# A change to a kernel

A Trainium2 kernel in raw Bass. Each change is traced through the code before it is run; then its result is given, and at the end why.

## The inputs

From the reference program:

~~~python
kernel_name = 'mk_seq_postln_d2_jaxref_r4_43b3ae'
~~~

The reference program's inputs, by name, type and shape:

~~~text
L0_attn_x: float32 [1, 4096, 512]
L0_attn_wq: float32 [512, 512]
L0_attn_wk: float32 [512, 512]
L0_attn_wv: float32 [512, 512]
L0_attn_wo: float32 [512, 512]
L0_attn_fq1_w: float32 [32, 32]
L0_attn_fq1_b: float32 [32]
L0_attn_fq2_w: float32 [32, 32]
L0_attn_fq2_b: float32 [32]
L0_attn_fk1_w: float32 [32, 32]
L0_attn_fk1_b: float32 [32]
L0_attn_fk2_w: float32 [32, 32]
L0_attn_fk2_b: float32 [32]
L0_attn_norm_w: float32 [32]
L0_ffn_w_gating: float32 [2, 512, 2048]
L0_ffn_w_linear: float32 [2048, 512]
L1_attn_Wq: float32 [512, 128]
L1_attn_bq: float32 [128]
L1_attn_Wk: float32 [512, 128]
L1_attn_bk: float32 [128]
L1_attn_Wv: float32 [512, 128]
L1_attn_bv: float32 [128]
L1_attn_Wo: float32 [128, 512]
L1_attn_bo: float32 [512]
L1_ffn_W_base: float32 [512, 512]
L1_ffn_b_base: float32 [512]
L1_ffn_A_s: float32 [512, 16]
L1_ffn_B_s: float32 [16, 512]
L1_ffn_A_r: float32 [6, 512, 16]
L1_ffn_B_r: float32 [6, 16, 512]
L1_ffn_W_router: float32 [512, 6]
L1_ffn_b_router: float32 [6]
~~~

## The kernel

This version passes the check below. Parts that the changes do not touch are left out, as marked.

~~~python
from contextlib import ExitStack
import numpy as np
import concourse.bass as bass
from concourse import mybir
F32 = mybir.dt.float32
F32R = mybir.dt.float32r
BF16 = mybir.dt.bfloat16
FP8 = mybir.dt.float8e4
U8 = mybir.dt.uint8
ALU = mybir.AluOpType
ACT = mybir.ActivationFunctionType
AX_X = mybir.AxisListType.X
P = 128
T, D = 4096, 512
BT = 512
NB = T // BT
CH = BT // P
DC = D // P
H, DK = 16, 32
G = P // DK
HID = 2048
HC = HID // P
E, R = 6, 16
EPS = 1e-5
NEG = -1e30
GELU_CUBE = 0.044677734375
GELU_SCALE = 0.796875
class Steps:
    def __init__(self, sem, names, ahead=2):
        self.sem, self.names, self.ahead, self.next = sem, list(names), ahead, 0
        self.index = {n: k + 1 for k, n in enumerate(self.names)}
        assert len(self.index) == len(self.names)
    def credit(self):
        return self.sem, self.ahead * len(self.names)
    def done(self, *name):
        assert self.names[self.next] == name, (self.names[self.next], name)
        self.next = (self.next + 1) % len(self.names)
        return self.sem, 1
    def at(self, block, *name, back=0):
        return self.sem, (block + (self.ahead - back)) * len(self.names) + self.index[name]
class Banks:
    def __init__(self, jobs):
        self.jobs = {j[0]: k for k, j in enumerate(jobs)}
        self.list = jobs
    def bank(self, *name):
        return self.list[self.jobs[name]][1]
    def free(self, *name):
        k = self.jobs[name]
        mine = [j for j, x in enumerate(self.list) if x[1] == self.list[k][1]]
        where = mine.index(k)
        before, back = (mine[where - 1], 0) if where else (mine[-1], 1)
        steps, step = self.list[before][2]
        return steps, step, back
def wait_for(eng, block, *needs):
    last = {}
    for steps, name, *back in needs:
        back = back[0] if back else 0
        place = -back * len(steps.names) + steps.index[name]
        if id(steps) not in last or last[id(steps)][0] < place:
            last[id(steps)] = (place, steps, name, back)
    for _, steps, name, back in last.values():
        eng.wait_ge(*steps.at(block, *name, back=back))
def merge(first, second, cost, lead=0):
    def places(side, jobs):
        total, at = sum(cost[j[0]] for j in jobs), 0.0
        for j in jobs:
            yield (at + cost[j[0]] / 2) / total, side, j
            at += cost[j[0]]
    start, first = [(0, j) for j in first[:lead]], first[lead:]
    return start + [(side, j) for _, side, j in sorted([*places(0, first), *places(1, second)], key=lambda x: x[0])]
def skewed_blocks(eng):
    yield "front", (0, None), (0, None)
    with eng.Fori(0, NB // 2 - 1) as i:
        for u in range(2):
            yield "both", (i * 2 + u + 1, i * 2 + u), (1 - u, u)
    yield "both", (NB - 1, NB - 2), (1, 0)
    yield "back", (None, NB - 1), (None, 1)
def attached(sequence, after):
    return [(side, step) for side, job in sequence for step in after.get(job, ())]
def blocks_loop(eng):
    with eng.Fori(0, NB // 2) as i:
        for parity in range(2):
            yield i * 2 + parity, parity
def split3(tensor, out, hi_w, lo_w, hi_x, lo_x, first, last):
    tensor.matmul(out, hi_w, hi_x, start=first, stop=False, skip_group_check=True)
    tensor.matmul(out, hi_w, lo_x, start=False, stop=False, skip_group_check=True)
    return tensor.matmul(out, lo_w, hi_x, start=False, stop=last, skip_group_check=True)
def as_f32(ap):
    return ap.bitcast(F32)
class Scope:
    def __init__(self, nc, stack):
        self.nc, self.stack = nc, stack
    def sb(self, name, shape, dt):
        return self.stack.enter_context(self.nc.sbuf_tensor(name, shape, dt))
    def sem(self, name):
        return self.stack.enter_context(self.nc.semaphore(name))
def stage_a(nc, a, bank, const, passed, w8g_dram, w8l_dram, x1_dram):
    ident = const["ident"]
    with ExitStack() as stack:
# ... lines 100 to 112 left out
        xh = s.sb("xh", [P, DC, BT], F32R)
# ... lines 114 to 116 left out
        tt = s.sb("tt", [P, 2, BT], F32)
        qf = s.sb("qf", [P, 2, DC, BT], F32)
        kf = s.sb("kf", [P, 2, DC, BT], F32)
        vv = s.sb("vv", [P, 2, CH, D], F32)
        kt = s.sb("kt", [P, 2, D], F32)
        sm = s.sb("sm", [P, 2, G, DC, P], F32)
        kv = s.sb("kv", [P, 2, G, P], F32)
        ms = s.sb("ms", [P, 2, H], F32)
        rms = s.sb("rms", [P, 2, H], F32)
        on = s.sb("on", [P, 2, D], F32)
        oh = s.sb("oh", [P, 2, DC, P], F32R)
        ol = s.sb("ol", [P, 2, DC, P], F32R)
        bs = s.sb("bs", [P, CH, 6], F32)
        mv = s.sb("mv", [P, CH, 2], F32)
        var = s.sb("var", [P, CH], F32)
        rstd = s.sb("rstd", [P, CH], F32)
        wst = s.sb("wst", [P, (HID + 2 * D) // 2], F32)
        wr8 = s.sb("wr8", [P, (HID + 2 * D) // 2], FP8)
        nat = [qf[:, 0, :, :], kf[:, 0, :, :], vv[:, 0, :, :], qf[:, 1, :, :]]
# ... lines 136 to 143 left out
        pro_pe = s.sem("a_pro_pe")
        pro_act = s.sem("a_pro_act")
        pro_dve = s.sem("a_pro_dve")
        chunks = range(CH)
        front = [("x", k) for k in range(DC)]
        front += [("q", 0), ("q", 1), ("q1", 0), ("q2", 0), ("q", 2), ("q1", 1), ("q2", 1), ("q", 3),
                  ("q1", 2), ("q2", 2), ("k", 0), ("q1", 3), ("q2", 3), ("k", 1), ("k1", 0), ("k2", 0),
                  ("k", 2), ("k1", 1), ("k2", 1), ("k", 3), ("k1", 2), ("k2", 2), ("v", 0), ("k1", 3),
                  ("k2", 3), ("v", 1), ("v", 2), ("v", 3)]
        back = [("kt", 0), ("s", 0, 0), ("s", 0, 1), ("st", 0), ("kt", 1), ("s", 1, 0), ("o", 0), ("s", 1, 1), ("st", 1),
                ("kt", 2), ("s", 2, 0), ("oT", 0), ("o", 1), ("s", 2, 1), ("st", 2), ("y", 0),
                ("kt", 3), ("s", 3, 0), ("oT", 1), ("o", 2), ("s", 3, 1), ("st", 3), ("y", 1),
                ("oT", 2), ("o", 3), ("y", 2), ("oT", 3), ("y", 3)]
        cost = {"x": 1, "q": 12, "k": 12, "v": 12, "q1": 3, "q2": 3, "k1": 3, "k2": 3,
                "kt": 1, "s": 8, "st": 4, "o": 12, "oT": 1, "y": 12}
        both = merge(front, back, cost)
        sequences = {"front": [(0, j) for j in front], "both": both, "back": [(1, j) for j in back]}
        dve_after = {("x", k): [("xl", k)] for k in range(DC)}
        act_after = {("x", k): [("xh", k)] for k in range(DC)}
        for kind in "qk":
            for m in range(DC):
                act_after[kind, m] = [(kind + "h", m)]
                dve_after[kind, m] = [(kind + "l", m)]
                act_after[kind + "1", m] = [("t" + kind, m)]
                dve_after[kind + "2", m] = [(kind + "f", m)]
        dve_after["q", 2] += [("w8", 0)]
        dve_after["k", 3] += [("w8", 1)]
        pool_after = {}
        for c in chunks:
            act_after["v", c] = [("v", c)]
            act_after["kt", c] = [("kt", c)]
            for h in range(2):
                dve_after["s", c, h] = [("sm", c, 2 * h), ("sm", c, 2 * h + 1)]
            act_after["o", c] = [("sq", c)]
            dve_after["o", c] = [("sum", c), ("eps", c)]
            pool_after["o", c] = [("rms", c)]
            dve_after["st", c] = [("kv", c)]
            act_after["oT", c] = [("oh", c)]
            dve_after["oT", c] = [("ol", c)]
            dve_after["y", c] = [("y", c), ("bs", c), ("ba", c), ("var", c)]
            pool_after["y", c] = [("rstd", c)]
        for c in chunks:
            before = back[back.index(("oT", c)) - 1]
            dve_after[before] = [("on", c)] + dve_after.get(before, [])
        for c in range(CH - 1):
# ... lines 189 to 191 left out
        def steps(name, after, ends=("", "")):
            return [Steps(s.sem(f"a_{name}_{half}"), [x for j in jobs for x in after.get(j, ()) if x[0] != "store"])
                    for half, jobs in (("front", front), ("back", back))]
        V, A, L = steps("dve", dve_after), steps("act", act_after), steps("pool", pool_after)[1]
        L = [None, L]
        M = [Steps(s.sem("a_pe_front"), front), Steps(s.sem("a_pe_back"), back)]
        fronts = {"x": (V[0], "xl"), "q": (V[0], "ql"), "k": (V[0], "kl"), "q1": (A[0], "tq"), "q2": (V[0], "qf"),
                  "k1": (A[0], "tk"), "k2": (V[0], "kf"), "v": (A[0], "v")}
        front_banks = Banks([(n, r % 2, (fronts[n[0]][0], (fronts[n[0]][1], *n[1:]))) for r, n in enumerate(front)])
        backs = {"kt": (A[1], "kt"), "o": (V[1], "on"), "st": (V[1], "kv"), "oT": (V[1], "ol"), "y": (V[1], "y")}
        jobs = []
        for n in back:
            if n[0] == "s":
                jobs += [((*n, j), 2 + j, (V[1], ("sm", n[1], 2 * n[2] + j))) for j in range(2)]
            else:
                where = {"kt": 7, "oT": 7, "y": 7, "st": 6, "o": 4 + n[1] % 2}[n[0]]
                jobs.append((n, where, (backs[n[0]][0], (backs[n[0]][1], *n[1:]))))
        back_banks = Banks(jobs)
        B = [front_banks, back_banks]
        with nc.Block() as block:
            @block.sync
            def _(sp):
                for n, w in enumerate(("wq", "wk", "wv", "wo")):
                    sp.dma_start(nat[n], a["L0_attn_" + w].rearrange("(t p) i -> p t i", p=P)).then_inc(w_in, 16)
                sp.dma_start(xin[:, :, :], a["x_blocks"][0]).then_inc(x_in, 16)
# ... lines 217 to 222 left out
                for g in range(G):
                    sp.dma_start(nw[DK * g:DK * (g + 1), :], a["L0_attn_norm_w"].rearrange("(d a) -> d a", a=1)).then_inc(small_in, 16)
                def front_loads(b, last=False, first=False):
                    for half in range(2):
                        wait_for(sp, b, (V[0], ("w8", 1), 1) if half == 0 else (V[0], ("w8", 0)))
# ... lines 228 to 247 left out
            def _(pool):
                nc.gpsimd.sem_inc(*L[1].credit())
                for part, (bf, b), _ in skewed_blocks(pool):
                    for side, (kind, *c) in attached(sequences[part], pool_after):
# ... lines 252 to 255 left out
                        elif kind == "rms":
                            c, = c
                            pool.wait_ge(*V[1].at(b, "eps", c))
                            nc.gpsimd.tensor_tensor(rms[:, c % 2, :], ms[:, c % 2, :], const["mhalf"][:, 0:H], ALU.pow).then_inc(*L[1].done("rms", c))
                        else:
                            c, = c
# ... lines 262 to 265 left out
            def _(dve):
# ... lines 267 to 269 left out
                nc.vector.memset(fqn[:, :, :], 0.0).then_inc(made, 1)
                nc.vector.memset(kv[:, 0, :, :], 0.0).then_inc(pro_dve, 1)
                dve.wait_ge(small_in, 16 * (2 * 4 * G + G))
                nc.vector.tensor_scalar(fqs[:, :], fqb[:, 0:1], float(DK) ** -0.5, None, ALU.mult).then_inc(pro_dve, 1)
                for g in range(4 * DC):
                    n, k = g // DC, g % DC
# ... lines 276 to 282 left out
                def step(side, name, b, u):
                    kind, c = name[0], name[1]
                    v, done = nc.vector, V[side].done(*name)
                    if kind in ("xl", "ql", "kl"):
                        wait_for(dve, b, (A[0], (kind[0] + "h", c)))
                        out, hi = (xl[:, c, :], xh[:, c, :]) if kind == "xl" else (pl[:, c % 2, :], ph[:, c % 2, :])
                        v.tensor_tensor(out, bank[B[0].bank(kind[0], c)][:, :], as_f32(hi), ALU.subtract).then_inc(*done)
                    elif kind == "w8":
                        dve.wait_ge(w8_in, b * 64 + (c + 1) * 32)
                        dve.wait_ge(w8_moved, b * 64 + (c + 1) * 32)
                        dve.sem_inc(passed[dve.engine])
                        v.tensor_copy(wr8[:, :], wst[:, :], saturate=True).then_inc(*done)
                    elif kind in ("qf", "kf"):
                        out, col = (qf, 1) if kind == "qf" else (kf, 3)
                        needs = [(A[0], ("t" + kind[0], c)), (M[0], (kind[0] + "2", c))]
                        if c == 0:
                            needs.append((M[1], ("o", CH - 1), 2))
                        wait_for(dve, b, *needs)
                        v.scalar_tensor_tensor(out[:, u, c, :], bank[B[0].bank(kind[0] + "2", c)][:, :], fqb[:, col:col + 1], tt[:, c % 2, :], ALU.add, ALU.mult).then_inc(*done)
                    elif kind == "sm":
                        j = name[2]
                        wait_for(dve, b, (M[1], ("s", c, j // 2)))
                        v.tensor_tensor(sm[:, c % 2, j, :, :], bank[2 + j % 2][:, :].rearrange("p (g q) -> p g q", g=DC), tri, ALU.mult).then_inc(*done)
                    elif kind == "kv":
                        wait_for(dve, b, (M[1], ("st", c)))
                        v.tensor_tensor(kv[:, (c + 1) % 2, :, :], bank[6][:, :].rearrange("p (g q) -> p g q", g=G), bdm, ALU.mult).then_inc(*done)
                    elif kind == "sum":
                        wait_for(dve, b, (A[1], ("sq", c)))
                        v.tensor_reduce(ms[:, c % 2, :], on[:, c % 2, :].rearrange("p (h d) -> p h d", h=H), AX_X, ALU.add).then_inc(*done)
                    elif kind == "eps":
                        wait_for(dve, b, (V[1], ("sum", c)))
                        v.tensor_scalar(ms[:, c % 2, :], ms[:, c % 2, :], 1.0 / DK, EPS, ALU.mult, ALU.add).then_inc(*done)
                    elif kind == "on":
                        wait_for(dve, b, (L[1], ("rms", c)))
                        v.tensor_tensor(on[:, c % 2, :].rearrange("p (h d) -> p h d", h=H), bank[4 + c % 2][:, :].rearrange("p (h d) -> p h d", h=H),
                                        rms[:, c % 2, :, None].broadcast_to([P, H, DK]), ALU.mult).then_inc(*done)
                    elif kind == "ol":
                        wait_for(dve, b, (A[1], ("oh", c)))
                        v.tensor_tensor(ol[:, c % 2, :, :].rearrange("p m t -> p (m t)"), bank[7][:, :], as_f32(oh[:, c % 2, :, :]).rearrange("p m t -> p (m t)"), ALU.subtract).then_inc(*done)
                    elif kind == "y":
                        wait_for(dve, b, (M[1], ("y", c)))
                        if c == 0:
                            dve.wait_ge(xr_in, b * 16 + 16)
                        v.tensor_tensor(xr[:, c, :], bank[7][:, :], xr[:, c, :], ALU.add).then_inc(*done)
                    elif kind == "bs":
                        wait_for(dve, b, (V[1], ("y", c)))
                        v.bn_stats(bs[:, c, :], xr[:, c, :]).then_inc(*done)
                    elif kind == "ba":
                        wait_for(dve, b, (V[1], ("bs", c)))
                        dve.sem_inc(passed[dve.engine])
                        v.bn_aggr(mv[:, c, :], bs[:, c, :]).then_inc(*done)
                    elif kind == "var":
                        wait_for(dve, b, (V[1], ("ba", c)))
                        v.tensor_scalar(var[:, c:c + 1], mv[:, c, 1:2], EPS, None, ALU.add).then_inc(*done)
                    else:
                        wait_for(dve, b, (L[1], ("rstd", c)))
                        v.tensor_scalar(xr[:, c, :], xr[:, c, :], mv[:, c, 0:1], rstd[:, c:c + 1], ALU.subtract, ALU.mult).then_inc(*done)
# ... lines 340 to 343 left out
            def _(act):
                for half in A:
                    nc.scalar.sem_inc(*half.credit())
                act.wait_ge(small_in, 16 * (2 * 4 * G + G))
                for g in range(4 * DC):
                    n, k = g // DC, g % DC
                    act.wait_ge(pro_pe, g + 1)
                    nc.scalar.activation(wh[:, n, k, :], bank[g % 8][:, :], ACT.Identity, scale=1.0 if n < 3 else nw[:, 0:1]).then_inc(pro_act, 1)
                act.wait_ge(pro_pe, 4 * DC + 1)
                nc.scalar.activation(fqh[:, :, :].rearrange("p n f -> p (n f)"), bank[0][:, :], ACT.Identity).then_inc(pro_act, 1)
                def step(side, name, b, u):
                    kind, c = name
                    job, func, kw = {"xh": "x", "qh": "q", "kh": "k", "tq": "q1", "tk": "k1", "v": "v", "kt": "kt", "sq": "o", "oh": "oT"}[kind], ACT.Identity, {}
                    needs = [(M[side], (job, c))]
                    if kind == "xh":
                        out = xh[:, c, :]
                    elif kind in ("qh", "kh"):
                        out = ph[:, c % 2, :]
                    elif kind == "tq":
                        out, kw = tt[:, c % 2, :], dict(bias=fqs[:, 0:1], scale=float(DK) ** -0.5)
                    elif kind == "tk":
                        out, kw = tt[:, c % 2, :], dict(bias=fqb[:, 2:3])
                    elif kind == "v":
                        out = vv[:, u, c, :]
                        if c == 0:
                            needs.append((M[1], ("o", CH - 1), 2))
                    elif kind == "kt":
                        out = kt[:, c % 2, :]
                    elif kind == "sq":
                        out, func = on[:, c % 2, :], ACT.Square
                    else:
                        out = oh[:, c % 2, :, :].rearrange("p m t -> p (m t)")
                    wait_for(act, b, *needs)
                    nc.scalar.activation(out, bank[B[side].bank(job, c)][:, :], func, **kw).then_inc(*A[side].done(*name))
                for part, blocks, parity in skewed_blocks(act):
                    for side, name in attached(sequences[part], act_after):
                        step(side, name, blocks[side], parity[side])
            @block.tensor
            def _(pe):
# ... lines 383 to 399 left out
                def job(side, name, b, u):
# ... lines 401 to 406 left out
                    if kind == "x":
                        wait_for(pe, b, free)
                        if m == 0:
                            pe.wait_ge(x_in, b * 16 + 16)
                        for c in chunks:
                            last = t.transpose(out[:, c * P:(c + 1) * P], xin[:, c, tokens], ident[:, :])
                    elif kind in ("q", "k"):
                        wait_for(pe, b, free, (V[0], ("xl", DC - 1)))
                        n = ("q", "k").index(kind)
                        for k in range(DC):
                            last = split3(t, out[:, :], wh[:, n, k, tokens], wl[:, n, k, tokens], xh[:, k, :], xl[:, k, :], k == 0, k == DC - 1)
                    elif kind in ("q1", "q2", "k1", "k2"):
                        wait_for(pe, b, free, (V[0], (kind[0] + "l", m)))
                        n = ("q1", "q2", "k1", "k2").index(kind)
                        last = split3(t, out[:, :], fqh[:, n, :], fql[:, n, :], ph[:, m % 2, :], pl[:, m % 2, :], True, True)
                    elif kind == "v":
                        wait_for(pe, b, free)
                        for k in range(DC):
                            last = split3(t, out[:, :], xh[:, k, tokens], xl[:, k, tokens], wh[:, 2, k, :], wl[:, 2, k, :], k == 0, k == DC - 1)
                    elif kind == "kt":
                        wait_for(pe, b, free, (V[0], ("kf", DC - 1)))
                        for k in range(DC):
                            last = t.transpose(out[:, k * P:(k + 1) * P], kf[:, u, k, tokens], ident[:, :])
                    elif kind == "s":
                        half = name[2]
                        wait_for(pe, b, (V[0], ("kf", DC - 1)), *[B[1].free("s", m, half, j) for j in range(2)])
                        for g in range(DC):
                            for j in range(2):
                                rows = slice(DK * (2 * half + j), DK * (2 * half + j + 1))
                                last = t.matmul(bank[2 + j][:, g * P:(g + 1) * P], kf[rows, u, g, tokens], qf[rows, u, g, tokens], start=True, stop=True, skip_group_check=True)
                    elif kind == "o":
                        state_of = (V[1], ("kv", CH - 1), 1) if m == 0 else (V[1], ("kv", m - 1))
                        wait_for(pe, b, free, state_of, (V[1], ("sm", m, G - 1)), (A[0], ("v", m)))
                        for g in range(DC):
                            t.matmul(out[:, g * P:(g + 1) * P], qf[:, u, g, tokens], kv[:, m % 2, g, :], start=g == 0, stop=False, skip_group_check=True)
                        for j in range(G):
                            for g in range(DC):
                                cols = slice(g * P + DK * j, g * P + DK * (j + 1))
                                last = t.matmul(out[:, cols], sm[:, m % 2, j, g, :], vv[:, u, m, cols], start=False, stop=(j, g) == (G - 1, DC - 1), skip_group_check=True)
                    elif kind == "st":
                        wait_for(pe, b, free, (A[1], ("kt", m)), (A[0], ("v", m)))
                        for g in range(DC):
                            cols = slice(g * P, (g + 1) * P)
                            last = t.matmul(out[:, cols], kt[:, m % 2, cols], vv[:, u, m, cols], start=False, stop=True, skip_group_check=True)
                    elif kind == "oT":
                        wait_for(pe, b, free, (V[1], ("on", m)))
                        for k in range(DC):
                            last = t.transpose(out[:, k * P:(k + 1) * P], on[:, m % 2, k * P:(k + 1) * P], ident[:, :])
                    else:
                        wait_for(pe, b, free, (V[1], ("ol", m)))
                        for k in range(DC):
                            last = split3(t, out[:, :], oh[:, m % 2, k, :], ol[:, m % 2, k, :], wh[:, 3, k, :], wl[:, 3, k, :], k == 0, k == DC - 1)
                    last.then_inc(*M[side].done(*name))
                for part, blocks, parity in skewed_blocks(pe):
                    for side, name in sequences[part]:
                        job(side, name, blocks[side], parity[side])
def stage_b(nc, a, bank, psum, const, passed, w8g_dram, w8l_dram, kqv, x1_dram, x2_dram):
    ident = const["ident"]
    with ExitStack() as stack:
# ... lines 466 to 479 left out
        xh = s.sb("b_xh", [P, DC, BT], F32R)
# ... lines 481 to 498 left out
        back = [("y", c) for c in chunks] + [("norm", 0)] + [("x2", k) for k in range(DC)] + [("split", 0), ("K", 0), ("Q", 0), ("V", 0)]
# ... lines 500 to 502 left out
        act_after, dve_after, pool_after = {}, {}, {}
# ... lines 504 to 526 left out
        def steps(name, after):
            return [Steps(s.sem(f"b_{name}_{half}"), [x for j in jobs for x in after.get(j, ()) if x[0] != "store"])
                    for half, jobs in (("front", front), ("back", back))]
        V, A, L = steps("dve", dve_after), steps("act", act_after), steps("pool", pool_after)
        M = [Steps(s.sem("b_pe_front"), [j for j in front if j[0] not in pauses]), Steps(s.sem("b_pe_back"), [j for j in back if j[0] not in pauses])]
        readers = {"x": (A[0], "x8"), "g": (A[0], "g16"), "u": (A[0], "u16"), "y": (A[1], "y16"), "x2": (V[1], "xl"),
                   "K": (V[1], "Kl"), "Q": (V[1], "Ql"), "V": (V[1], "Vl")}
        B = [Banks([(n, 2 * (r % 3), (readers[n[0]][0], (readers[n[0]][1], n[1]))) for r, n in enumerate(M[0].names)]),
             Banks([(n, 6 + r % 2, (readers[n[0]][0], (readers[n[0]][1], n[1]))) for r, n in enumerate(M[1].names)])]
        def two_banks(*name):
            w = B[0].bank(*name)
            return psum[:, w:w + 2, :]
        def slot_before(j):
            return (j - 3, 0) if j >= 3 else (max(x for x in range(pairs) if x % 3 == j % 3), 1)
        with nc.Block() as block:
            @block.sync
            def _(sp):
                sp.dma_start(xin[:, :, :], x1_dram[0]).then_inc(x_in, 16)
                for h in range(2):
                    cols = slice(h * HID // 2, (h + 1) * HID // 2)
                    sp.dma_start(w8g[:, :, cols].bitcast(U8), w8g_dram[:, :, cols]).then_inc(up_in[h], 16)
                sp.dma_start(w8l[:, :, :].bitcast(U8), w8l_dram).then_inc(down_in, 16)
                for n, w in enumerate(("Wk", "Wq", "Wv")):
# ... lines 550 to 567 left out
                def step(side, name, b, u):
                    kind, c = name
                    if kind == "prod":
                        wait_for(pool, b, (V[0], ("gelu", c)), (A[0], ("u16", c)))
                        nc.gpsimd.tensor_tensor(q16[:, c % 3, :], q16[:, c % 3, :], u16[:, c % 3, :], ALU.mult).then_inc(*L[0].done(*name))
                    elif kind == "rstd":
                        pool.wait_ge(*V[1].at(b, "var", c))
                        nc.gpsimd.tensor_tensor(rstd[:, c:c + 1], var[:, c:c + 1], const["mhalf"][:, 0:1], ALU.pow).then_inc(*L[1].done(*name))
                    else:
                        pool.wait_ge(*V[1].at(b, "norm", CH - 1))
                        pool.sem_inc(passed[pool.engine])
                        nc.gpsimd.dma_start(x2_dram[b], xr[:, :, :]).then_inc(stored, 16)
# ... lines 580 to 584 left out
            def _(act):
                for half in A:
                    nc.scalar.sem_inc(*half.credit())
                def step(side, name, b, u):
                    kind, c = name
                    done = A[side].done(*name)
                    if kind == "tanh":
                        act.wait_ge(*V[0].at(b, "arg", c))
                        nc.scalar.activation(q16[:, c % 3, :], q16[:, c % 3, :], ACT.Tanh).then_inc(*done)
                    elif kind in ("g16", "u16"):
                        old, back = slot_before(c)
                        wait_for(act, b, (M[0], (kind[0], c)), (V[0], ("gelu", old), back) if kind == "g16" else (L[0], ("prod", old), back))
                        out = (g16 if kind == "g16" else u16)[:, c % 3, :].rearrange("p (a t) -> p a t", a=2)
                        nc.scalar.activation(out, two_banks(kind[0], c), ACT.Identity).then_inc(*done)
                    elif kind == "x8":
                        act.wait_ge(*M[0].at(b, "x", c))
                        act.sem_inc(passed[act.engine])
                        nc.scalar.activation(x8[:, 2 * c:2 * c + 2, :], two_banks("x", c), ACT.Identity, saturate=False).then_inc(*done)
                    else:
                        job = {"y16": "y", "xh": "x2"}.get(kind, kind[0])
                        out = {"y16": lambda: y16[:, c, :], "xh": lambda: xh[:, c, :]}.get(kind, lambda: kqv[kind][:, b, :])()
                        kw = {"Kh": dict(bias=bkq[:, 0:1]), "Qh": dict(bias=bkq[:, 1:2])}.get(kind, {})
                        act.wait_ge(*M[1].at(b, job, c))
                        if kind in ("Kh", "Qh", "Vh"):
                            act.sem_inc(passed[act.engine])
                        nc.scalar.activation(out, bank[B[1].bank(job, c)][:, :], ACT.Identity, **kw).then_inc(*done)
                for part, blocks, parity in skewed_blocks(act):
                    for side, name in attached(sequences[part], act_after):
                        step(side, name, blocks[side], parity[side])
                    if part == "front":
                        act.wait_ge(w_in, 16 * 5)
                        nc.scalar.activation(wh[:, :, :, :], nat[:, :, :, :], ACT.Identity).then_inc(pro_act, 1)
            @block.vector
            def _(dve):
                for half in V:
                    nc.vector.sem_inc(*half.credit())
                def step(side, name, b, u):
# ... lines 622 to 635 left out
                    elif kind == "inner":
                        dve.wait_ge(*V[0].at(b, "scaled", j))
                        v.tensor_tensor(q, q, x, ALU.add).then_inc(*done)
                    elif kind == "arg":
                        dve.wait_ge(*V[0].at(b, "inner", j))
                        v.tensor_scalar(q, q, GELU_SCALE, None, ALU.mult).then_inc(*done)
                    elif kind == "half":
                        dve.wait_ge(*A[0].at(b, "tanh", j))
                        v.tensor_scalar(q, q, 1.0, 0.5, ALU.add, ALU.mult).then_inc(*done)
                    elif kind == "gelu":
                        dve.wait_ge(*V[0].at(b, "half", j))
                        v.tensor_tensor(q, q, x, ALU.mult).then_inc(*done)
                    elif kind == "a8":
                        wait_for(dve, b, (L[0], ("prod", j)), *[(M[1], ("y", CH - 1), 2)] * (j == 0))
                        dve.sem_inc(passed[dve.engine])
                        v.tensor_copy(act8[:, u, 2 * j:2 * j + 2, :], q.rearrange("p (a t) -> p a t", a=2), saturate=True).then_inc(*done)
                    elif kind == "y":
                        if j == 0:
                            dve.wait_ge(xr_in, b * 16 + 16)
                        dve.wait_ge(*A[1].at(b, "y16", j))
                        v.tensor_tensor(xr[:, j, :], y16[:, j, :], xr[:, j, :], ALU.add).then_inc(*done)
                    elif kind == "bs":
                        dve.wait_ge(*V[1].at(b, "y", j))
# ... lines 659 to 663 left out
                    elif kind == "var":
                        dve.wait_ge(*V[1].at(b, "ba", j))
                        v.tensor_scalar(var[:, j:j + 1], mv[:, j, 1:2], EPS, None, ALU.add).then_inc(*done)
                    elif kind == "norm":
                        dve.wait_ge(*L[1].at(b, "rstd", j))
                        v.tensor_scalar(xr[:, j, :], xr[:, j, :], mv[:, j, 0:1], rstd[:, j:j + 1], ALU.subtract, ALU.mult).then_inc(*done)
                    elif kind == "xl":
                        dve.wait_ge(*A[1].at(b, "xh", j))
                        v.tensor_tensor(xl[:, j, :], bank[B[1].bank("x2", j)][:, :], as_f32(xh[:, j, :]), ALU.subtract).then_inc(*done)
                    else:
                        w = kind[0]
# ... lines 675 to 678 left out
                        else:
                            n = "KQ".index(w)
                            v.scalar_tensor_tensor(out, src, bkq[:, n:n + 1], hi, ALU.add, ALU.subtract).then_inc(*done)
                for part, blocks, parity in skewed_blocks(dve):
                    for side, name in attached(sequences[part], dve_after):
# ... lines 684 to 690 left out
            def _(pe):
                for half in M:
                    nc.tensor.sem_inc(*half.credit())
                def job(side, name, b, u, part):
                    kind, m = name
                    t = nc.tensor
                    free = B[side].free(*name)
                    out = two_banks(*name) if side == 0 else bank[B[1].bank(*name)]
                    if kind == "x":
                        wait_for(pe, b, free)
                        if m == 0:
                            pe.wait_ge(x_in, b * 16 + 16)
# ... lines 703 to 705 left out
                    elif kind in ("g", "u"):
                        if part == "front" and m % (pairs // 2) == 0:
                            pe.wait_ge(up_in[m // (pairs // 2)], 16)
                        wait_for(pe, b, free, (A[0], ("x8", 1)))
                        pe.sem_inc(passed[pe.engine])
                        tile = 0 if kind == "g" else DC
# ... lines 712 to 741 left out
def stage_c(nc, a, bank, const, kqv, x2_dram, x3_dram):
    ident = const["ident"]
    Kh, Kl, Qh, Ql, Vh, Vl = (kqv[w].rearrange("p b t -> p (b t)") for w in ("Kh", "Kl", "Qh", "Ql", "Vh", "Vl"))
    AHEAD, SLOTS = 2, 4
    with ExitStack() as stack:
# ... lines 747 to 765 left out
        oh = s.sb("c_oh", [P, BT], F32R)
        ol = s.sb("c_ol", [P, BT], F32R)
# ... lines 768 to 778 left out
        def tiles(i):
            return CH * (i + 1)
        def max_jobs(i):
            return [("mx", i, q, k) for q in range(CH) for k in range(i + 1)]
# ... lines 783 to 827 left out
        V = Steps(s.sem("c_dve"), dve_order, 0)
        A = Steps(s.sem("c_act"), act_order, 0)
        L = Steps(s.sem("c_pool"), pool_order, 0)
        M = Steps(s.sem("c_pe"), order, 0)
        reader = {"mx": (V, "mx"), "s": (A, "exp"), "pv": (V, "ol"), "L": (V, "rl"), "y": (V, "y")}
        last_use, bank_of, free = {}, {}, {}
# ... lines 834 to 1006 left out
                        wait_for(pe, 0, *needs, (L, ("sum", i, tiles(i) - 1)))
# ... lines 1008 to 1014 left out
def stage_d(nc, a, bank, const, passed, x3_dram, out_blocks):
    ident = const["ident"]
    HR = R + E * R
    HN = HR + E
    with ExitStack() as stack:
# ... lines 1020 to 1033 left out
        xh = s.sb("d_xh", [P, 2, DC, BT], F32R)
# ... lines 1035 to 1038 left out
        top = s.sb("d_top", [P, CH, 8], F32)
# ... lines 1040 to 1060 left out
        back = [("hT", 0)] + [("r", c) for c in chunks]
# ... lines 1062 to 1064 left out
        act_after = {("x", k): [("xh", k)] for k in range(DC)}
        dve_after = {("x", k): [("xl", k)] for k in range(DC)}
# ... lines 1067 to 1072 left out
        pool_after = {}
# ... lines 1074 to 1078 left out
        def steps(name, after):
            return [Steps(s.sem(f"d_{name}_{half}"), [x for j in jobs for x in after.get(j, ()) if x[0] != "store"])
                    for half, jobs in (("front", front), ("back", back))]
        V, A, L = steps("dve", dve_after), steps("act", act_after), steps("pool", pool_after)
        M = [Steps(s.sem("d_pe_front"), [j for j in front if j[0] != "gate"]), Steps(s.sem("d_pe_back"), back)]
        B = [Banks([(("x", k), k, (V[0], ("xl", k))) for k in range(DC)] + [(("h", 0), 4, (V[0], ("hr", 0)))]),
# ... lines 1085 to 1126 left out
                def step(side, name, b, u):
                    kind, k = name
                    done = A[side].done(*name)
                    if kind == "xh":
                        wait_for(act, b, (M[0], ("x", k)), *[(M[1], ("r", CH - 1), 2)] * (k == 0))
                        nc.scalar.activation(xh[:, u, k, :], bank[k][:, :], ACT.Identity).then_inc(*done)
                    elif kind == "exp":
                        act.wait_ge(*V[0].at(b, "shift", 0))
                        nc.scalar.activation(g8[:, :, 0:E], lg[:, :, :], ACT.Exp).then_inc(*done)
                    else:
                        act.wait_ge(*M[1].at(b, "hT", 0))
                        nc.scalar.activation(hh[:, :], bank[B[1].bank("hT", 0)][0:HR + 1, :], ACT.Identity).then_inc(*done)
# ... lines 1139 to 1154 left out
                def after(b, side, *name):
                    dve.wait_ge(*V[side].at(b, *name))
# ... lines 1157 to 1282 left out
def make_constants(nc, const):
    with nc.Block() as block, nc.semaphore("const_made") as made:
# ... lines 1285 to 1301 left out
def program(nc, a, out):
    a = dict(a)
    tokens = a["L0_attn_x"].rearrange("a t d -> (a t) d")
    blocked = "(b c p) d -> b p c d"
    a["x_blocks"] = tokens.rearrange(blocked, c=CH, p=P)
    a["w_gating_rows"] = a["L0_ffn_w_gating"].rearrange("a (k p) n -> (a k) p n", p=P)
    a["w_linear_rows"] = a["L0_ffn_w_linear"].rearrange("(b t p) n -> b p t n", t=2, p=P)
    out_blocks = out.rearrange("a t d -> (a t) d").rearrange(blocked, c=CH, p=P)
    x1_dram = nc.dram_tensor("x1_dram", (T, D), F32, kind="Internal").ap().rearrange(blocked, c=CH, p=P)
    x2_dram = nc.dram_tensor("x2_dram", (T, D), F32, kind="Internal").ap().rearrange(blocked, c=CH, p=P)
    x3_dram = nc.dram_tensor("x3_dram", (T, D), F32, kind="Internal").ap().rearrange(blocked, c=CH, p=P)
    with ExitStack() as stack:
        s = Scope(nc, stack)
        psum = stack.enter_context(nc.psum_tensor("psum", [P, 8, 512], F32))
        bank = [psum[:, n, :] for n in range(8)]
        const = {n: s.sb(n, [P, P], F32) for n in ("ident", "keep", "same_head")}
        const["mhalf"] = s.sb("mhalf", [P, H], F32)
        passed = {e.engine: s.sem(n) for n, e in (("act_passed", nc.scalar), ("dve_passed", nc.vector), ("pe_passed", nc.tensor), ("pool_passed", nc.gpsimd), ("sp_passed", nc.sync))}
        make_constants(nc, const)
        w8g_dram = nc.dram_tensor("w8g_dram", (P, NB, HID), U8, kind="Internal").ap()
        w8l_dram = nc.dram_tensor("w8l_dram", (P, NB, 2 * D), U8, kind="Internal").ap()
        stage_a(nc, a, bank, const, passed, w8g_dram, w8l_dram, x1_dram)
        with ExitStack() as stack8:
            s8 = Scope(nc, stack8)
            kqv = {n: s8.sb(n, [P, NB, BT], F32R) for n in ("Kh", "Kl", "Qh", "Ql", "Vh", "Vl")}
            stage_b(nc, a, bank, psum, const, passed, w8g_dram, w8l_dram, kqv, x1_dram, x2_dram)
            stage_c(nc, a, bank, const, kqv, x2_dram, x3_dram)
        stage_d(nc, a, bank, const, passed, x3_dram, out_blocks)
_OUTS = [((1, T, D), "float32")]
def kernel(**inputs):
# ... lines 1332 to 1335 left out
    for name, value in inputs.items():
        arr = np.ascontiguousarray(value)
        arrays[f"in_{name}"] = arr
        args[name] = nc.dram_tensor(f"in_{name}", arr.shape, mybir.dt.from_np(arr.dtype), kind="ExternalInput").ap()
    out = nc.dram_tensor("out_0", (1, T, D), F32, kind="ExternalOutput").ap()
# ... lines 1341 to 1344 left out
~~~

## The check

Each version is built for the chip and then run in the instruction-level simulator with its race detector on. The run must end, and the outputs must be finite and agree with the reference within bounds. A version can fail by a data race, a semaphore race, a deadlock, NaN or inf, wrong values, a read of memory that it has not written, or a refusal by the build. The simulator fills memory that was never written with NaN and refuses most reads of bytes that still belong to an earlier tile.

## Change 1, to the kernel above

~~~diff
--- before.py
+++ after.py
@@ -123,7 +123,8 @@
         kv = s.sb("kv", [P, 2, G, P], F32)
         ms = s.sb("ms", [P, 2, H], F32)
         rms = s.sb("rms", [P, 2, H], F32)
-        on = s.sb("on", [P, 2, D], F32)
+        ot = s.sb("ot", [P, DC, P], F32)
+        on = s.sb("on", [P, D], F32)
         oh = s.sb("oh", [P, 2, DC, P], F32R)
         ol = s.sb("ol", [P, 2, DC, P], F32R)
         bs = s.sb("bs", [P, CH, 6], F32)
@@ -150,12 +151,12 @@
                   ("q1", 2), ("q2", 2), ("k", 0), ("q1", 3), ("q2", 3), ("k", 1), ("k1", 0), ("k2", 0),
                   ("k", 2), ("k1", 1), ("k2", 1), ("k", 3), ("k1", 2), ("k2", 2), ("v", 0), ("k1", 3),
                   ("k2", 3), ("v", 1), ("v", 2), ("v", 3)]
-        back = [("kt", 0), ("s", 0, 0), ("s", 0, 1), ("st", 0), ("kt", 1), ("s", 1, 0), ("o", 0), ("s", 1, 1), ("st", 1),
-                ("kt", 2), ("s", 2, 0), ("oT", 0), ("o", 1), ("s", 2, 1), ("st", 2), ("y", 0),
-                ("kt", 3), ("s", 3, 0), ("oT", 1), ("o", 2), ("s", 3, 1), ("st", 3), ("y", 1),
-                ("oT", 2), ("o", 3), ("y", 2), ("oT", 3), ("y", 3)]
+        back = [("kt", 0), ("s", 0, 0), ("s", 0, 1), ("st", 0), ("kt", 1), ("s", 1, 0), ("o", 0), ("s", 1, 1), ("r", 0), ("st", 1),
+                ("kt", 2), ("s", 2, 0), ("o", 1), ("oT", 0), ("s", 2, 1), ("r", 1), ("st", 2), ("y", 0),
+                ("kt", 3), ("s", 3, 0), ("o", 2), ("oT", 1), ("s", 3, 1), ("r", 2), ("st", 3), ("y", 1),
+                ("o", 3), ("oT", 2), ("r", 3), ("y", 2), ("oT", 3), ("y", 3)]
         cost = {"x": 1, "q": 12, "k": 12, "v": 12, "q1": 3, "q2": 3, "k1": 3, "k2": 3,
-                "kt": 1, "s": 8, "st": 4, "o": 12, "oT": 1, "y": 12}
+                "kt": 2, "s": 5, "st": 4, "o": 9, "r": 2, "oT": 2, "y": 12}
         both = merge(front, back, cost)
         sequences = {"front": [(0, j) for j in front], "both": both, "back": [(1, j) for j in back]}
         dve_after = {("x", k): [("xl", k)] for k in range(DC)}
@@ -174,9 +175,10 @@
             act_after["kt", c] = [("kt", c)]
             for h in range(2):
                 dve_after["s", c, h] = [("sm", c, 2 * h), ("sm", c, 2 * h + 1)]
-            act_after["o", c] = [("sq", c)]
-            dve_after["o", c] = [("sum", c), ("eps", c)]
-            pool_after["o", c] = [("rms", c)]
+            act_after["o", c] = [("ot", c)]
+            act_after["r", c] = [("sq", c)]
+            dve_after["r", c] = [("sum", c), ("eps", c)]
+            pool_after["r", c] = [("rms", c)]
             dve_after["st", c] = [("kv", c)]
             act_after["oT", c] = [("oh", c)]
             dve_after["oT", c] = [("ol", c)]
@@ -198,13 +200,13 @@
         fronts = {"x": (V[0], "xl"), "q": (V[0], "ql"), "k": (V[0], "kl"), "q1": (A[0], "tq"), "q2": (V[0], "qf"),
                   "k1": (A[0], "tk"), "k2": (V[0], "kf"), "v": (A[0], "v")}
         front_banks = Banks([(n, r % 2, (fronts[n[0]][0], (fronts[n[0]][1], *n[1:]))) for r, n in enumerate(front)])
-        backs = {"kt": (A[1], "kt"), "o": (V[1], "on"), "st": (V[1], "kv"), "oT": (V[1], "ol"), "y": (V[1], "y")}
+        backs = {"kt": (A[1], "kt"), "o": (A[1], "ot"), "r": (V[1], "on"), "st": (V[1], "kv"), "oT": (V[1], "ol"), "y": (V[1], "y")}
         jobs = []
         for n in back:
             if n[0] == "s":
                 jobs += [((*n, j), 2 + j, (V[1], ("sm", n[1], 2 * n[2] + j))) for j in range(2)]
             else:
-                where = {"kt": 7, "oT": 7, "y": 7, "st": 6, "o": 4 + n[1] % 2}[n[0]]
+                where = {"kt": 7, "oT": 7, "y": 7, "st": 6, "o": 4, "r": 5}[n[0]]
                 jobs.append((n, where, (backs[n[0]][0], (backs[n[0]][1], *n[1:]))))
         back_banks = Banks(jobs)
         B = [front_banks, back_banks]
@@ -308,13 +310,13 @@
                         v.tensor_tensor(kv[:, (c + 1) % 2, :, :], bank[6][:, :].rearrange("p (g q) -> p g q", g=G), bdm, ALU.mult).then_inc(*done)
                     elif kind == "sum":
                         wait_for(dve, b, (A[1], ("sq", c)))
-                        v.tensor_reduce(ms[:, c % 2, :], on[:, c % 2, :].rearrange("p (h d) -> p h d", h=H), AX_X, ALU.add).then_inc(*done)
+                        v.tensor_reduce(ms[:, c % 2, :], on[:, :].rearrange("p (h d) -> p h d", h=H), AX_X, ALU.add).then_inc(*done)
                     elif kind == "eps":
                         wait_for(dve, b, (V[1], ("sum", c)))
                         v.tensor_scalar(ms[:, c % 2, :], ms[:, c % 2, :], 1.0 / DK, EPS, ALU.mult, ALU.add).then_inc(*done)
                     elif kind == "on":
                         wait_for(dve, b, (L[1], ("rms", c)))
-                        v.tensor_tensor(on[:, c % 2, :].rearrange("p (h d) -> p h d", h=H), bank[4 + c % 2][:, :].rearrange("p (h d) -> p h d", h=H),
+                        v.tensor_tensor(on[:, :].rearrange("p (h d) -> p h d", h=H), bank[5][:, :].rearrange("p (h d) -> p h d", h=H),
                                         rms[:, c % 2, :, None].broadcast_to([P, H, DK]), ALU.mult).then_inc(*done)
                     elif kind == "ol":
                         wait_for(dve, b, (A[1], ("oh", c)))
@@ -353,7 +355,7 @@
                 nc.scalar.activation(fqh[:, :, :].rearrange("p n f -> p (n f)"), bank[0][:, :], ACT.Identity).then_inc(pro_act, 1)
                 def step(side, name, b, u):
                     kind, c = name
-                    job, func, kw = {"xh": "x", "qh": "q", "kh": "k", "tq": "q1", "tk": "k1", "v": "v", "kt": "kt", "sq": "o", "oh": "oT"}[kind], ACT.Identity, {}
+                    job, func, kw = {"xh": "x", "qh": "q", "kh": "k", "tq": "q1", "tk": "k1", "v": "v", "kt": "kt", "ot": "o", "sq": "r", "oh": "oT"}[kind], ACT.Identity, {}
                     needs = [(M[side], (job, c))]
                     if kind == "xh":
                         out = xh[:, c, :]
@@ -369,8 +371,11 @@
                             needs.append((M[1], ("o", CH - 1), 2))
                     elif kind == "kt":
                         out = kt[:, c % 2, :]
+                    elif kind == "ot":
+                        out = ot[:, :, :].rearrange("p g t -> p (g t)")
+                        needs.append((M[1], ("r", c - 1)) if c else (M[1], ("r", CH - 1), 1))
                     elif kind == "sq":
-                        out, func = on[:, c % 2, :], ACT.Square
+                        out, func = on[:, :], ACT.Square
                     else:
                         out = oh[:, c % 2, :, :].rearrange("p m t -> p (m t)")
                     wait_for(act, b, *needs)
@@ -438,11 +443,15 @@
                         state_of = (V[1], ("kv", CH - 1), 1) if m == 0 else (V[1], ("kv", m - 1))
                         wait_for(pe, b, free, state_of, (V[1], ("sm", m, G - 1)), (A[0], ("v", m)))
                         for g in range(DC):
-                            t.matmul(out[:, g * P:(g + 1) * P], qf[:, u, g, tokens], kv[:, m % 2, g, :], start=g == 0, stop=False, skip_group_check=True)
-                        for j in range(G):
-                            for g in range(DC):
+                            t.matmul(out[:, g * P:(g + 1) * P], kv[:, m % 2, g, :], qf[:, u, g, tokens], start=g == 0, stop=False, skip_group_check=True)
+                        for g in range(DC):
+                            for j in range(G):
                                 cols = slice(g * P + DK * j, g * P + DK * (j + 1))
-                                last = t.matmul(out[:, cols], sm[:, m % 2, j, g, :], vv[:, u, m, cols], start=False, stop=(j, g) == (G - 1, DC - 1), skip_group_check=True)
+                                last = t.matmul(out[DK * j:DK * (j + 1), g * P:(g + 1) * P], vv[:, u, m, cols], sm[:, m % 2, j, g, :], start=False, stop=(g, j) == (DC - 1, G - 1), skip_group_check=True)
+                    elif kind == "r":
+                        wait_for(pe, b, free, (A[1], ("ot", m)))
+                        for k in range(DC):
+                            last = t.transpose(out[:, k * P:(k + 1) * P], ot[:, k, :], ident[:, :])
                     elif kind == "st":
                         wait_for(pe, b, free, (A[1], ("kt", m)), (A[0], ("v", m)))
                         for g in range(DC):
@@ -451,7 +460,7 @@
                     elif kind == "oT":
                         wait_for(pe, b, free, (V[1], ("on", m)))
                         for k in range(DC):
-                            last = t.transpose(out[:, k * P:(k + 1) * P], on[:, m % 2, k * P:(k + 1) * P], ident[:, :])
+                            last = t.transpose(out[:, k * P:(k + 1) * P], on[:, k * P:(k + 1) * P], ident[:, :])
                     else:
                         wait_for(pe, b, free, (V[1], ("ol", m)))
                         for k in range(DC):
~~~

### Trace

1. Inventory, hunk by hunk.
 - Allocation: `on` shrinks from [P,2,D] to [P,D]. New `ot` [P,DC,P] F32 appears.
 - `back` gains `("r", c)`, each `o` moves ahead of the neighbouring `oT`, and the costs change.
 - Attachments: ACT `ot` goes to `o`. `sq`, `sum`, `eps` and `rms` go to `r`.
 - Banks: `o` always 4, released by `ot`. `r` always 5, released by `on`.
 - DVE `sum` and `on` use the single `on`. `on` reads bank 5.
 - ACT: new `ot` branch with an extra need. `sq` reads job `r`.
 - PE `o`: operands swapped, output transposed, head matmuls on partitions 32j. New `r` transposes. `oT` reads the single `on`.

2. Space and shapes. `on` drops from 4096 to 2048 bytes per partition and `ot` adds 4*128*4 = 2048, so the net is zero. `ot` rearranged "p g t -> p (g t)" is [128,512], matching one 2 KiB bank. Space closes.

3. Is the transposed product the same number? The old one was `qf[feat,tok].T @ kv[feat,feat']`, giving [tok,feat']. The new one is `kv.T @ qf`, giving [feat',tok] at column group g. Old head term: `sm[key,query].T @ vv[key,cols]`. New: `vv[key,cols].T @ sm[key,query]`, a 32 x 128 result. For g=1, j=2, cols are 192..223, that is, rows 64..95 of group 1. The write is `out[64:96, 128:256]`, the same rows that `kv` gives for those features. `r` transposes each group: `out[:, k*P:(k+1)*P]` gets [tok, feat of group k]. Bank 5 therefore holds the layout that bank 4/5 held. The values agree.

4. Do the accumulate bits hold? The g=0 state matmul has `start=True`, M=128, so it clears bank 4 in all four quadrants. g=1..3 find clear bits and overwrite, setting theirs. All 512 columns in all quadrants are then set. Each of 16 head matmuls has `start=False`, lands on 32 partitions of one quadrant, and adds. The first (g=0,j=0) adds to columns 0..127 of partitions 0..31, and the last (g=3,j=3) to columns 384..511 of 96..127. No clear occurs in between. The result is the full sum.

5. Are the operands legal? Each head matmul has K=128, M=32, N=128. The Trainium skill's TensorE page allows output starts at 0/32/64/96 as column tiles. Its PSUM page warns about different row tiles in one bank; here every matmul spans all 128 rows, so they are column tiles in disjoint quadrants. SBUF inputs start at partition 0. ACT reads bank 4 and writes F32 SBUF. The `r` transpose is fp32 with the fp32 `ident`, like `kt`. Pool still touches only `ms` and `rms`. No refusal is visible.

6. Is `ot` safe with one slot? The write is `ot(c)` on ACT after `(M[1],("o",c))` and `("r",c-1)`. `wait_for` keeps the later place of the two on M[1]. For c=1, `o1` follows `r0` in `back`, so `o1` governs and covers `r0`. For c=3, `o3` follows `r2`. For c=0 the need is `r3` one block back, covered by `o0` of this block. At b=0 that wait alone would be (0+2-1)*len+index, below the 2*len credit. The reader `r` waits `(A[1],("ot",m))`. Both directions close.

7. Is the single `on` overwritten before `oT` reads it? `sq(1)` waits for PE `r1`. The order is `o1, oT0, s21, r1`, so `oT0` is earlier on PE, where matmuls complete in program order. `r2` follows `oT1`, `r3` follows `oT2`, and the next block's `r0` follows `oT3`. As for the DVE write: `r(c)`'s free names `on(c-1)`, so `sq(c)` follows `on(c-1)` transitively, including its bank 5 read. `on(c)` over `sum(c)`'s input: `on` waits rms, rms waits `eps`, eps waits `sum`. The suspicion fails at the order in `back`, `oT(c-1)` before `r(c)`, and for the DVE write at `where: "r": 5` with reader `on`.

8. Where is `on` issued now, and can it deadlock? `before = back[index(oT,c)-1]` gives `o1`, `o2`, `o3`, `y2` for c=0..3. On DVE, `on0` comes at `o1`, while `sum0, eps0` came at `r0`. `r1` needs `on0` through its bank free: `o1` precedes `r1`. `r2` needs `on1` at `o2`, `r3` needs `on2` at `o3`, and the next `r0` needs `on3` at `y2`. `oT3` needs `on3`, placed ahead of DVE's `y2` in the `y2` list, which needs `rms3` from Pool, placed at `r3` ahead of `rstd2`. `o(c+1)` needs bank 4's `ot(c)`, placed at `o(c)`. Each wait refers to an earlier attached place, so no cycle is found in the printed steps.

9. Bank 7 order is kt0 kt1 kt2 oT0 y0 kt3 oT1 y1 oT2 y2 oT3 y3. `kt3` waits `y0`'s DVE step, `oT1` waits ACT `kt3`, `oT2` waits DVE `y1`, `oT3` waits DVE `y2`. `Banks` computes these from `back` itself. All are earlier in sequence.

10. Double buffers that depend on order.
 - `sm(2)` reuses slot 0 after `s(2,0)`, which follows `o0`. `sm(3)` follows `o1`. Next `sm(0)` and `sm(1)` follow `o2` and `o3`.
 - `kv(1)` writes slot 0 after `st1`, past `o0`. `kv(2)` writes slot 1 after `st2`, past `o1`. `kv(3)` after `st3` is past `o2`. Next `kv(0)` is past `o3`.
 - `kt(3)` follows `st1`.
 - `oh(2)` follows `y0` and `oh(3)` follows `y1`.
 - `ms`/`rms` slot 0: `on0` precedes `sum2` on DVE and waited `rms0`. `rms2` waits `eps2`, whose count includes `on0`.
 All hold.

11. `qf` and `vv` by parity: the reuse wait names `("o", CH-1)` two blocks back. `vv` is also read by `st3`, and `st3` precedes `o3`. `kf`'s last readers `kt3` and `s31` precede it too. The wait still covers everything. `qf[:,u]` as the moving operand is read inside `o`, whose waits on `s`-produced `sm` imply `qf` is complete as before: PE issues `s` after `kf3`, which follows `qf3` on DVE.

12. First reads. `kv[:,0]` at b=0 comes from the memset. The PE wait on it belongs to left-out prologue lines, which the diff does not alter. `ot` is wholly written (512 columns, 128 partitions) before `r0`. Bank 5 before the first `r0` held prologue results; their release is in left-out lines too, and its first use now comes no earlier than in `r0`, after the prologue.

13. The left-out `for c in range(CH - 1)` body places later DVE work, presumably normalisation, among jobs that moved. Part of `job` that selects `out` and `free` is also left out. A fault there cannot be shown.

14. Weighing: the riskiest new access is `sq(c)` writing the one-slot `on` while `oT(c-1)` may read it. The PE order placing `oT(c-1)` before `r(c)`, with `needs = [(M[side], (job, c))]`, closes it. The partition-offset accumulation is closed by the bank-wide first `start`. No fault was found, so the forecast is a pass, with the residual risk in the unseen placement lines.

Verdict before the run: it passes the check (chance of passing: 88 in 100).

### Result

The version passed the check. It also gave the right result on a Trainium2 chip.

## Why change 1 passed

A near version was refused by the build:

~~~text
AssertionError: ran out of SBUF while allocating tensor wst (dt.float32[128, 1536]); need 6144B, have 5904B (base=223440, top=229344)
  line 1350, in kernel: program(nc, args, out)
  line 1332, in program: stage_a(nc, a, bank, const, passed, w8g_dram, w8l_dram, x1_dram)
  line 134, in stage_a: wst = s.sb("wst", [P, (HID + 2 * D) // 2], F32)
  line 94, in sb: return self.stack.enter_context(self.nc.sbuf_tensor(name, shape, dt))
~~~

From that version to this one:

~~~diff
--- before.py
+++ after.py
@@ -125,5 +125,5 @@
         rms = s.sb("rms", [P, 2, H], F32)
         ot = s.sb("ot", [P, DC, P], F32)
-        on = s.sb("on", [P, 2, D], F32)
+        on = s.sb("on", [P, D], F32)
         oh = s.sb("oh", [P, 2, DC, P], F32R)
         ol = s.sb("ol", [P, 2, DC, P], F32R)
@@ -311,5 +311,5 @@
                     elif kind == "sum":
                         wait_for(dve, b, (A[1], ("sq", c)))
-                        v.tensor_reduce(ms[:, c % 2, :], on[:, c % 2, :].rearrange("p (h d) -> p h d", h=H), AX_X, ALU.add).then_inc(*done)
+                        v.tensor_reduce(ms[:, c % 2, :], on[:, :].rearrange("p (h d) -> p h d", h=H), AX_X, ALU.add).then_inc(*done)
                     elif kind == "eps":
                         wait_for(dve, b, (V[1], ("sum", c)))
@@ -317,5 +317,5 @@
                     elif kind == "on":
                         wait_for(dve, b, (L[1], ("rms", c)))
-                        v.tensor_tensor(on[:, c % 2, :].rearrange("p (h d) -> p h d", h=H), bank[5][:, :].rearrange("p (h d) -> p h d", h=H),
+                        v.tensor_tensor(on[:, :].rearrange("p (h d) -> p h d", h=H), bank[5][:, :].rearrange("p (h d) -> p h d", h=H),
                                         rms[:, c % 2, :, None].broadcast_to([P, H, DK]), ALU.mult).then_inc(*done)
                     elif kind == "ol":
@@ -376,5 +376,5 @@
                         needs.append((M[1], ("r", c - 1)) if c else (M[1], ("r", CH - 1), 1))
                     elif kind == "sq":
-                        out, func = on[:, c % 2, :], ACT.Square
+                        out, func = on[:, :], ACT.Square
                     else:
                         out = oh[:, c % 2, :, :].rearrange("p m t -> p (m t)")
@@ -461,5 +461,5 @@
                         wait_for(pe, b, free, (V[1], ("on", m)))
                         for k in range(DC):
-                            last = t.transpose(out[:, k * P:(k + 1) * P], on[:, m % 2, k * P:(k + 1) * P], ident[:, :])
+                            last = t.transpose(out[:, k * P:(k + 1) * P], on[:, k * P:(k + 1) * P], ident[:, :])
                     else:
                         wait_for(pe, b, free, (V[1], ("ol", m)))
~~~

Two places could break: the SBUF total, and the reuse of the single-slot `on`. The new `ot` takes 4·128·4 = 2048 bytes per partition. The near version kept `on` as [P, 2, D], 4096 bytes, and the message shows `wst` needing 6144 bytes with 5904 left, 240 short. The passing line `on = s.sb("on", [P, D], F32)` gives back 2048 bytes, so 7952 are left before `wst`, about 1,800 after it, and about 260 after `wr8` (1536). That the shortage is real comes from the message; the sizes come from the code.

One slot is sound because `("oT", c-1)` stands before `("r", c)` in `back`, for example `("o", 1), ("oT", 0), ("s", 2, 1), ("r", 1)`. `sq` waits for its PE job `r`, and the PSUM page says matmuls complete in program order, so the transposes have read `on` before `sq` overwrites it. The bank's reader entry `"r": (V[1], "on")` likewise puts DVE's previous `on` write and bank 5 read before the next `r`.

The transposed `o` sums correctly because only the first matmul has `start=g == 0` true. By the PSUM page it clears bank 4 in all four quadrants, and the 16 head matmuls then add onto bits set by the state matmuls.

The trace in hindsight. The forecast was right. Step 7 decided the reuse of `on`, and step 2 the space (4096 - 2048 + 2048, net zero), which is exactly what the near version lost.

Two phrases are false. Step 1 says "each `o` moves ahead of the neighbouring `oT`"; `("o", 0)` keeps its place, and only three of the four move. Step 5 says "Pool still touches only `ms` and `rms`"; the printed `rms` step also reads `const["mhalf"]`, and `pool_after["y", c]` gives Pool the `rstd` step. The change alters only where `rms` is attached, so the forecast does not suffer.

Step 12 left bank 5 to unprinted lines, yet printed ones bear on it: `r0` now comes before the old first user `o1`, but it waits for `ot0` on ACT and follows `o0`, which waits for DVE's `sm`, both issued after the prologue on those engines.

Step 13 guessed "presumably normalisation" about left-out lines. The pass settles that doubt for the simulator, and the reported chip result was also right.

To carry over. When a change adds a staging buffer and pays for it by cutting another to one slot, add the bytes both ways, then check on the job list, for each old reader, either that it is a compute job of the same engine, issued before the job whose completion releases the next writer, or that this job or the next writer waits for it, directly or transitively.
